# Transformer layer with layer norm, rotary attention and gated feed-forward

A Trainium2 kernel in raw Bass, and a series of changes to it. Each change is traced through the code, then its result is given.

SyncE, TensorE, ScalarE, GpSimd and VectorE each run their own program, and only semaphore counts order them. The first phase transposes the weights and then, per block of four 128-token tiles, does the layer norm, the QKV projection with rotary embedding and the feed-forward part; it stores `y` and three-part bf16 splits of q and k in DRAM. The second phase runs one pipelined step per 128-token tile of a head: PSUM banks 0 to 3 hold scores for the row maximum, banks 4 to 6 form a ring for scores and transposes, and bank 7 accumulates probabilities times values. The negated row maximum is split into three bf16 parts in `stab`, transposed into `stabT` and sent by DMA into extra rows of `q_op`, so that the second score matmul subtracts it. The third phase transposes the attention output, multiplies it by `woT` and adds `y`.

## The inputs

The reference program's inputs, by name, type and shape:

~~~text
L0_attn_x: float32 [4, 2048, 256]
L0_attn_w_qkv: float32 [768, 256]
L0_attn_w_out: float32 [256, 256]
L0_ffn_w_gate: int32 [768, 256]
L0_ffn_w_up: int32 [768, 256]
L0_ffn_w_down: int32 [256, 768]
~~~

## The kernel

This version passes the check below.

~~~python
from contextlib import ExitStack
import concourse.bass as bass
from concourse import mybir
F32 = mybir.dt.float32
BF16 = mybir.dt.bfloat16
I32 = mybir.dt.int32
ALU = mybir.AluOpType
ACT = mybir.ActivationFunctionType
AX = mybir.AxisListType
P = 128
DH = 16
BANK = 512
TILES = 16
BLK = 4
PARTS = 3
Q_PART = [0, 1, 2, 0, 1, 0]
K_PART = [0, 0, 0, 1, 1, 2]
ROWS = len(Q_PART) * DH
SLOTS = 4
LAG = 3
RING = 3
UNROLL = SLOTS * TILES
EPS = 1e-5
QUANT_SCALE = 1.0 / 127.0
def layer_program(nc, x, w_qkv, w_out, w_gate, w_up, w_down, cos_tab, sin_tab, ident_in, out, y_dram, qk_dram):
    TOKENS, D = x.shape
    HID = w_gate.shape[0]
    H = D // DH
    KT = D // P
    HT = HID // P
    NT = TOKENS // P
    NBLK = NT // BLK
    HEADS = (TOKENS // (TILES * P)) * H
    SCALE = float(DH) ** -0.5
    assert D == 256 and KT == 2 and HEADS % SLOTS == 0
    x_blocks = x.rearrange("(k t p) d -> k p t d", p=P, t=BLK)
    y_blocks = y_dram.rearrange("(k t p) d -> k p t d", p=P, t=BLK)
    out_blocks = out.rearrange("(k t p) d -> k p t d", p=P, t=BLK)
    keep = ExitStack()
    def sb(stack, name, shape, dt=F32):
        return stack.enter_context(nc.sbuf_tensor(name, shape, dt))
    def sem(name):
        return keep.enter_context(nc.semaphore(name))
    ident = sb(keep, "ident", [P, P])
    ident16 = sb(keep, "ident16", [P, P], BF16)
    v_space = sb(keep, "v_space", [P, max(NT * D, (3 * D * D + 3 * 2 * HID * D + D * D) // P)])
    v_all = v_space[:, 0:NT * D].rearrange("p (t h d) -> p t h d", h=H, d=DH)
    woT = sb(keep, "woT", [P, KT, D])
    sa = ExitStack()
    wT = sb(sa, "wT", [P, 3 * KT * D + 2 * KT * HID + HT * D])
    o0 = 0
    wqkvT = wT[:, o0:o0 + KT * 3 * D].rearrange("p (k e) -> p k e", k=KT)
    o0 += KT * 3 * D
    wgT = wT[:, o0:o0 + KT * HID].rearrange("p (k e) -> p k e", k=KT)
    o0 += KT * HID
    wuT = wT[:, o0:o0 + KT * HID].rearrange("p (k e) -> p k e", k=KT)
    o0 += KT * HID
    wdT = wT[:, o0:o0 + HT * D].rearrange("p (k e) -> p k e", k=HT)
    cos_t = sb(sa, "cos_t", [P, NT, DH // 2])
    sin_t = sb(sa, "sin_t", [P, NT, DH])
    x_ln = sb(sa, "x_ln", [P, BLK, D])
    x_res = sb(sa, "x_res", [P, BLK, D])
    stats = sb(sa, "stats", [P, BLK, 6])
    mv = sb(sa, "mv", [P, BLK, 2])
    ve = sb(sa, "ve", [P, BLK])
    seed = sb(sa, "seed", [P, BLK], I32)
    rs = sb(sa, "rs", [P, 4, BLK])
    nt_a = sb(sa, "nt_a", [P, 3, BLK])
    nt_b = sb(sa, "nt_b", [P, 3, BLK])
    xn = sb(sa, "xn", [P, BLK, D])
    xnT = sb(sa, "xnT", [P, KT, BLK * P])
    rot_c = sb(sa, "rot_c", [P, 2, 2 * D])
    rot_s = sb(sa, "rot_s", [P, 2, 2 * D])
    qk_rot = sb(sa, "qk_rot", [P, 2, 2 * D])
    qk_rem = sb(sa, "qk_rem", [P, 2, 2 * D])
    parts = sb(sa, "parts", [P, 2, PARTS, 2 * D], BF16)
    staged = sb(sa, "staged", [P, PARTS, 2 * KT, BLK * P], BF16)
    silu = sb(sa, "silu", [P, 2, BANK])
    hT = sb(sa, "hT", [P, HT, BLK * P])
    y_blk = sb(sa, "y_blk", [P, BLK, D])
    n0 = 0
    nat = {}
    for nm, rows, cols in (("qkv", 3 * D, D), ("g", HID, D), ("u", HID, D), ("o", D, D), ("d", D, HID),
                           ("gi", HID, D), ("ui", HID, D), ("di", D, HID)):
        n = rows // P * cols
        nat[nm] = v_space[:, n0:n0 + n]
        if nm.endswith("i"):
            nat[nm] = nat[nm].bitcast(I32)
        nat[nm] = nat[nm].rearrange("p (t c) -> p t c", c=cols)
        n0 += n
    sa.close()
    sB = ExitStack()
    o_all = sb(sB, "o_all", [P, NT, H, DH])
    q_op = sb(sB, "q_op", [P, SLOTS, TILES * P], BF16)
    k_op = sb(sB, "k_op", [P, SLOTS, TILES * P], BF16)
    probs = sb(sB, "probs", [P, 2, TILES * P])
    v_op = sb(sB, "v_op", [P, 2, TILES, 32])
    row_max = sb(sB, "row_max", [P, 2, TILES, 2])
    neg_max = sb(sB, "neg_max", [P, TILES])
    neg_rem = sb(sB, "neg_rem", [P, TILES])
    stab = sb(sB, "stab", [P, P // TILES, TILES], BF16)
    stabT = sb(sB, "stabT", [PARTS * TILES, P], BF16)
    acc_sb = sb(sB, "acc_sb", [P, BANK])
    oT_sb = sb(sB, "oT_sb", [P, BANK])
    inv_sum = sb(sB, "inv_sum", [P, 4, 4])
    sB.close()
    n_c = BLK * D
    o_blk, oT, y_in, res = (v_space[:, 2 * n * n_c:2 * (n + 1) * n_c] for n in range(4))
    o_blk, y_in, res = (a.rearrange("p (j t d) -> p j t d", j=2, t=BLK) for a in (o_blk, y_in, res))
    oT = oT.rearrange("p (j k n) -> p j k n", j=2, k=KT)
    psum = keep.enter_context(nc.psum_tensor("psum", [P, 8 * BANK], F32))
    def bank(n, cols=BANK):
        return psum[:, n * BANK:n * BANK + cols]
    w_loaded = sem("w_loaded")
    ident_loaded = sem("ident_loaded")
    tables_loaded = sem("tables_loaded")
    ident16_ready = sem("ident16_ready")
    w_scaled = sem("w_scaled")
    wt_full = sem("wt_full")
    wt_saved = sem("wt_saved")
    x_loaded = sem("x_loaded")
    xres_loaded = sem("xres_loaded")
    ln_step = sem("ln_step")
    xn_ready = sem("xn_ready")
    xT_full = sem("xT_full")
    xT_saved = sem("xT_saved")
    pair_full = sem("pair_full")
    pair_used = sem("pair_used")
    silu_ready = sem("silu_ready")
    rope_ready = sem("rope_ready")
    qk_ready = sem("qk_ready")
    split_step = sem("split_step")
    parts_ready = sem("parts_ready")
    partsT_full = sem("partsT_full")
    partsT_saved = sem("partsT_saved")
    staged_out = sem("staged_out")
    down_full = sem("down_full")
    y_ready = sem("y_ready")
    y_out = sem("y_out")
    b_const = sem("b_const")
    qk_loaded = [sem(f"qk_loaded{s}") for s in range(SLOTS)]
    stab_loaded = sem("stab_loaded")
    s1_full = sem("s1_full")
    s1_used = sem("s1_used")
    s2_full = sem("s2_full")
    s2_used = sem("s2_used")
    pv_done = sem("pv_done")
    acc_saved = sem("acc_saved")
    v_ready = sem("v_ready")
    stab_step = sem("stab_step")
    sum_inv = sem("sum_inv")
    o_ready = sem("o_ready")
    c_gathered = sem("c_gathered")
    cT_full = sem("cT_full")
    cT_saved = sem("cT_saved")
    proj_full = sem("proj_full")
    yin_loaded = [sem("yin_loaded0"), sem("yin_loaded1")]
    res_ready = sem("res_ready")
    res_out = [sem("res_out0"), sem("res_out1")]
    wt_blocks = ([("o", j, k) for k in range(KT) for j in range(D // P)]
                 + [("qkv", j, k) for k in range(KT) for j in range(3 * D // P)]
                 + [("g", j, k) for k in range(KT) for j in range(HT)]
                 + [("u", j, k) for k in range(KT) for j in range(HT)]
                 + [("d", j, k) for k in range(HT) for j in range(D // P)])
    WG = len(wt_blocks) // 4
    PAIRS = BLK + HT
    LN_STEPS = 5 + 3 * 4
    N_STAGED = 2 * KT
    N1 = HEADS * TILES
    FIRST2 = TILES + LAG
    STAB_AT = TILES + 1
    SAVE_AT = FIRST2 + TILES + 1
    TURN_AT = SAVE_AT + 1
    NORM_AT = TURN_AT + 1
    VCOPY_AT = 10
    STEPS_B = N1 + (NORM_AT - TILES) + 1
    HEAD_ITEMS = 4 * TILES + 2
    assert HEAD_ITEMS % RING == 0
    PRO = NORM_AT
    BODIES = (N1 - PRO) // UNROLL
    def head_of(g, at):
        h, r = divmod(g - at, TILES)
        return h if r == 0 and 0 <= h < HEADS else None
    def sequence_of(h):
        n = h >> (H.bit_length() - 1)
        if not isinstance(h, int):
            n.max_val = HEADS // H - 1
        return n
    def before(g, at):
        return min(max((g - at + TILES - 1) // TILES, 0), HEADS)
    def items_before(g):
        return 4 * min(max(g - FIRST2, 0), N1) + before(g, STAB_AT) + before(g, TURN_AT)
    def extra_items(g):
        return (head_of(g, STAB_AT) is not None) + (head_of(g, TURN_AT) is not None)
    def run_steps(eng, step):
        for c in range(PRO):
            step(c, 0)
        if BODIES:
            with eng.Fori(0, BODIES) as i:
                for c in range(PRO, PRO + UNROLL):
                    step(c, i)
        for c in range(PRO + UNROLL * BODIES, STEPS_B):
            step(c, 0)
    block = keep.enter_context(nc.Block())
    @block.sync
    def _(sp):
        sp.dma_start(ident[:, :], ident_in).then_inc(ident_loaded, 16)
        sp.dma_start(nat["qkv"], w_qkv.rearrange("(t p) c -> p t c", p=P)).then_inc(w_loaded, 16)
        sp.dma_start(nat["o"], w_out.rearrange("(t p) c -> p t c", p=P)).then_inc(w_loaded, 16)
        sp.dma_start(nat["gi"], w_gate.rearrange("(t p) c -> p t c", p=P)).then_inc(w_loaded, 16)
        sp.dma_start(nat["ui"], w_up.rearrange("(t p) c -> p t c", p=P)).then_inc(w_loaded, 16)
        sp.dma_start(nat["di"], w_down.rearrange("(t p) c -> p t c", p=P)).then_inc(w_loaded, 16)
        sp.dma_start(x_ln[:, :, :], x_blocks[0]).then_inc(x_loaded, 16)
        sp.dma_start(cos_t[:, :, :], cos_tab).then_inc(tables_loaded, 16)
        sp.dma_start(sin_t[:, :, :], sin_tab).then_inc(tables_loaded, 16)
        def block_a(k, last):
            if not (isinstance(k, int) and k == 0):
                sp.wait_ge(y_ready, BLK * k)
            sp.dma_start(x_res[:, :, :], x_blocks[k]).then_inc(xres_loaded, 16)
            if not last:
                sp.wait_ge(xn_ready, k + 1)
                sp.dma_start(x_ln[:, :, :], x_blocks[k + 1]).then_inc(x_loaded, 16)
            sp.wait_ge(partsT_saved, BLK * (k + 1))
            for qg in range(2 * KT):
                dst = qk_dram[qg // KT, :, (qg % KT) * P:(qg % KT + 1) * P, bass.ds(k * (BLK * P), BLK * P)]
                sp.dma_start(dst.rearrange("a r n -> r a n"), staged[:, :, qg, :]).then_inc(staged_out, 16)
            sp.wait_ge(y_ready, BLK * (k + 1))
            sp.dma_start(y_blocks[k], y_blk[:, :, :]).then_inc(y_out, 16)
        block_a(0, False)
        with sp.Fori(1, NBLK - 1) as k:
            block_a(k, False)
        block_a(NBLK - 1, True)
        sp.wait_ge(staged_out, 16 * N_STAGED * NBLK)
        sp.wait_ge(y_out, 16 * NBLK)
        sp.wait_ge(down_full, BLK * NBLK)
        def load_head(hl, i):
            h = hl + SLOTS * i
            s = hl % SLOTS
            head = (h & (H - 1)) * DH
            tok = sequence_of(h) * (TILES * P)
            src = qk_dram[:, :, bass.ds(head, DH), bass.ds(tok, TILES * P)]
            r = 0
            for n in (3, 2, 1):
                sp.dma_start(q_op[r * DH:(r + n) * DH, s, :], src[0, 0:n]).then_inc(qk_loaded[s], 16)
                r += n
            for r in range(len(K_PART)):
                sp.dma_start(k_op[r * DH:(r + 1) * DH, s, :], src[1, K_PART[r]]).then_inc(qk_loaded[s], 16)
        def load_stab(hl, i):
            h = hl + SLOTS * i
            g = TILES * hl + STAB_AT
            sp.wait_ge(s2_used, items_before(g) + 1 + HEAD_ITEMS * SLOTS * i)
            dst = q_op[ROWS:ROWS + PARTS, hl % SLOTS, :].rearrange("a (t n) -> a t n", t=TILES)
            sp.dma_start(dst, stabT[:, :]).then_inc(stab_loaded, 16)
        load_head(0, 0)
        load_head(1, 0)
        for hl in range(SLOTS):
            load_stab(hl, 0)
            load_head(hl + 2, 0)
        with sp.Fori(0, HEADS // SLOTS - 2) as i:
            for hl in range(SLOTS, 2 * SLOTS):
                load_stab(hl, i)
                load_head(hl + 2, i)
        for hl in range(HEADS - SLOTS, HEADS):
            load_stab(hl, 0)
            if hl + 2 < HEADS:
                load_head(hl + 2, 0)
        sp.wait_ge(o_ready, HEADS)
        def load_y(n, j):
            sp.dma_start(y_in[:, j], y_blocks[2 * n + j]).then_inc(yin_loaded[j], 16)
        def store_out(n, j):
            sp.wait_ge(res_ready, 2 * (2 * n + j + 1))
            sp.dma_start(out_blocks[2 * n + j], res[:, j]).then_inc(res_out[j], 16)
        for j in range(2):
            load_y(0, j)
        with sp.Fori(0, NBLK // 2 - 1) as n:
            for j in range(2):
                store_out(n, j)
                load_y(n + 1, j)
        for j in range(2):
            store_out(NBLK // 2 - 1, j)
        for j in range(2):
            sp.wait_ge(res_out[j], 16 * (NBLK // 2))
    @block.tensor
    def _(pe):
        pe.wait_ge(ident_loaded, 16)
        pe.wait_ge(w_scaled, 3)
        pe.wait_ge(w_loaded, 80)
        for grp in range(WG):
            if grp >= 4:
                pe.wait_ge(wt_saved, grp - 3)
            for j in range(4):
                nm, r, c = wt_blocks[4 * grp + j]
                mm = pe.transpose(bank(grp % 4)[:, j * P:(j + 1) * P], nat[nm][:, r, c * P:(c + 1) * P], ident[:, :])
            mm.then_inc(wt_full, 1)
        pe.wait_ge(wt_saved, WG)
        pe.wait_ge(ident16_ready, 1)
        def block_a(k):
            pe.wait_ge(xn_ready, k + 1)
            if not (isinstance(k, int) and k == 0):
                pe.wait_ge(partsT_saved, BLK * k)
            for c in range(KT):
                for t in range(BLK):
                    mm = pe.transpose(bank(c)[:, t * P:(t + 1) * P], xn[:, t, c * P:(c + 1) * P], ident[:, :])
                mm.then_inc(xT_full, 1)
            def take_pair(u, k):
                if u >= 2 or not isinstance(k, int):
                    pe.wait_ge(pair_used, PAIRS * k + u - 1)
                elif k > 0:
                    pe.wait_ge(pair_used, PAIRS * k + u - 1)
            for t in range(BLK):
                if t == 0:
                    pe.wait_ge(xT_saved, KT * (k + 1))
                take_pair(t, k) if not (isinstance(k, int) and k == 0 and t < 2) else None
                a, b = 2 + 2 * (t % 2), 3 + 2 * (t % 2)
                for c in range(KT):
                    pe.matmul(bank(a), xnT[:, c, t * P:(t + 1) * P], wqkvT[:, c, 0:2 * D], start=(c == 0), stop=(c == KT - 1))
                for c in range(KT):
                    mm = pe.matmul(bank(b, D), xnT[:, c, t * P:(t + 1) * P], wqkvT[:, c, 2 * D:3 * D],
                                   start=(c == 0), stop=(c == KT - 1))
                mm.then_inc(pair_full, 1)
            for j in range(HT):
                take_pair(BLK + j, k)
                a, b = 2 + 2 * (j % 2), 3 + 2 * (j % 2)
                for w, dst in ((wgT, a), (wuT, b)):
                    for c in range(KT):
                        mm = pe.matmul(bank(dst), w[:, c, j * P:(j + 1) * P], xnT[:, c, :], start=(c == 0), stop=(c == KT - 1))
                mm.then_inc(pair_full, 1)
                if j < BLK:
                    pe.wait_ge(parts_ready, BLK * k + j + 1)
                    if j == 0:
                        pe.wait_ge(xT_saved, KT * (k + 1))
                    else:
                        pe.wait_ge(partsT_saved, BLK * k + j)
                    turned = psum[:, 0:2 * BANK].bitcast(BF16)
                    for n in range(PARTS * 2 * KT):
                        a, qg = divmod(n, 2 * KT)
                        mm = pe.transpose(turned[:, n * P:(n + 1) * P], parts[:, j % 2, a, qg * P:(qg + 1) * P], ident16[:, :])
                    mm.then_inc(partsT_full, 1)
            for t in range(BLK):
                if t == 0:
                    pe.wait_ge(pair_used, PAIRS * (k + 1))
                if t >= 2 or not (isinstance(k, int) and k == 0):
                    pe.wait_ge(y_ready, BLK * k + t - 1)
                for j in range(HT):
                    mm = pe.matmul(bank(6 + t % 2, D), hT[:, j, t * P:(t + 1) * P], wdT[:, j, :],
                                   start=(j == 0), stop=(j == HT - 1))
                mm.then_inc(down_full, 1)
        block_a(0)
        with pe.Fori(1, NBLK) as k:
            block_a(k)
        pe.wait_ge(b_const, 4)
        pe.wait_ge(y_ready, BLK * NBLK)
        pe.wait_ge(partsT_saved, BLK * NBLK)
        def max_half(c, i, half):
            hl, t = divmod(c, TILES)
            if t == 0 and half == 0:
                nd = 16 * (3 + len(K_PART))
                pe.wait_ge(qk_loaded[hl % SLOTS], nd * (hl // SLOTS + 1 + i))
            n = 2 * c + half
            if n >= 2:
                pe.wait_ge(s1_used, n - 1 + 2 * UNROLL * i)
            s = hl % SLOTS
            for j in range(2):
                cols = (2 * half + j) * BANK
                mm = pe.matmul(bank(2 * half + j), q_op[0:ROWS, s, t * P:(t + 1) * P], k_op[0:ROWS, s, cols:cols + BANK],
                               start=True, stop=True)
            mm.then_inc(s1_full, 1)
        def step(c, i):
            item = items_before(c)
            def take_bank(item):
                if item >= RING:
                    pe.wait_ge(s2_used, item - RING + 1 + HEAD_ITEMS * SLOTS * i)
                return 4 + item % RING
            if c < N1:
                max_half(c, i, 0)
            h = head_of(c, STAB_AT)
            if h is not None:
                pe.wait_ge(stab_step, 5 * (h + 1 + SLOTS * i))
                b = take_bank(item)
                pe.transpose(bank(b).bitcast(BF16)[:, 0:P], stab[:, :, :].rearrange("p a t -> p (a t)"),
                             ident16[:, :]).then_inc(s2_full, 1)
                item += 1
            h = head_of(c, TURN_AT)
            if h is not None:
                pe.wait_ge(acc_saved, h + 1 + SLOTS * i)
                b = take_bank(item)
                for n in range(4):
                    mm = pe.transpose(bank(b)[:, n * P:(n + 1) * P], acc_sb[:, n * P:(n + 1) * P], ident[:, :])
                mm.then_inc(s2_full, 1)
                item += 1
            g2 = c - FIRST2
            for j in range(4):
                if j == 2 and c < N1:
                    max_half(c, i, 1)
                if 0 <= g2 < N1:
                    h, t = divmod(g2, TILES)
                    if t == 0 and j == 0:
                        pe.wait_ge(stab_loaded, 16 * (h + 1 + SLOTS * i))
                    b = take_bank(item)
                    pe.matmul(bank(b), k_op[0:ROWS + PARTS, h % SLOTS, t * P:(t + 1) * P],
                              q_op[0:ROWS + PARTS, h % SLOTS, j * BANK:(j + 1) * BANK],
                              start=True, stop=True).then_inc(s2_full, 1)
                    item += 1
            g3 = g2 - 1
            if 0 <= g3 < N1:
                h, t = divmod(g3, TILES)
                if t == 0:
                    pe.wait_ge(v_ready, h + 1 + SLOTS * i)
                    if h >= 1:
                        pe.wait_ge(acc_saved, h + SLOTS * i)
                pe.wait_ge(s2_used, items_before(c - 1) + extra_items(c - 1) + 4 + HEAD_ITEMS * SLOTS * i)
                for j in range(4):
                    mm = pe.matmul(bank(7)[32 * j:32 * j + 32, :], v_op[:, h % 2, t, :], probs[:, g3 % 2, j * BANK:(j + 1) * BANK],
                                   start=(t == 0), stop=(t == TILES - 1), tile_position=(0, 32 * j))
                mm.then_inc(pv_done, 1)
        run_steps(pe, step)
        def block_c(n, j, first):
            k = 2 * n + j
            pe.wait_ge(c_gathered, k + 1)
            if not first:
                pe.wait_ge(cT_saved, KT * (k - 1))
            for c in range(KT):
                for t in range(BLK):
                    mm = pe.transpose(bank(2 * j + c)[:, t * P:(t + 1) * P], o_blk[:, j, t, c * P:(c + 1) * P], ident[:, :])
                mm.then_inc(cT_full, 1)
        def block_c2(n, j, first):
            k = 2 * n + j
            pe.wait_ge(cT_saved, KT * (k + 1))
            if not first:
                pe.wait_ge(res_ready, 2 * (k - 1))
            for t in range(BLK):
                for c in range(KT):
                    mm = pe.matmul(psum[:, (4 + 2 * j) * BANK + t * D:(4 + 2 * j) * BANK + (t + 1) * D],
                                   oT[:, j, c, t * P:(t + 1) * P], woT[:, c, :], start=(c == 0), stop=(c == KT - 1))
                if t % 2 == 1:
                    mm.then_inc(proj_full, 1)
        pe.wait_ge(s1_used, 2 * N1)
        pe.wait_ge(s2_used, items_before(STEPS_B))
        for j in range(2):
            block_c(0, j, True)
        for j in range(2):
            block_c2(0, j, True)
        with pe.Fori(1, NBLK // 2) as n:
            for j in range(2):
                block_c(n, j, False)
            for j in range(2):
                block_c2(n, j, False)
    @block.scalar
    def _(act):
        for grp in range(WG):
            act.wait_ge(wt_full, grp + 1)
            dst = woT[:, :, :].rearrange("p k e -> p (k e)") if grp == 0 else wT[:, (grp - 1) * BANK:grp * BANK]
            nc.scalar.activation(dst, bank(grp % 4), ACT.Copy).then_inc(wt_saved, 1)
        def block_a(k):
            for c in range(KT):
                act.wait_ge(xT_full, KT * k + c + 1)
                nc.scalar.activation(xnT[:, c, :], bank(c), ACT.Copy).then_inc(xT_saved, 1)
            for j in range(HT):
                act.wait_ge(pair_full, PAIRS * k + BLK + j + 1)
                nc.scalar.activation(silu[:, j % 2, :], bank(2 + 2 * (j % 2)), ACT.Silu).then_inc(silu_ready, 1)
                if j < BLK:
                    if j == 0 and not (isinstance(k, int) and k == 0):
                        act.wait_ge(staged_out, 16 * N_STAGED * k)
                    act.wait_ge(partsT_full, BLK * k + j + 1)
                    nc.scalar.activation(staged[:, :, :, j * P:(j + 1) * P],
                                         psum[:, 0:2 * BANK].bitcast(BF16)[:, 0:PARTS * 2 * KT * P].rearrange(
                                             "p (a q n) -> p a q n", a=PARTS, q=2 * KT),
                                         ACT.Copy).then_inc(partsT_saved, 1)
        block_a(0)
        with act.Fori(1, NBLK) as k:
            block_a(k)
        act.wait_ge(down_full, BLK * NBLK)
        act.wait_ge(y_ready, BLK * NBLK)
        act.wait_ge(y_out, 16 * NBLK)
        act.wait_ge(staged_out, 16 * N_STAGED * NBLK)
        def step(c, i):
            item = items_before(c)
            def arrived(item):
                act.wait_ge(s2_full, item + 1 + HEAD_ITEMS * SLOTS * i)
                return 4 + item % RING
            h = head_of(c, SAVE_AT)
            if h is not None:
                act.wait_ge(pv_done, TILES * (h + 1 + SLOTS * i))
                nc.scalar.activation(acc_sb[:, :], bank(7), ACT.Copy).then_inc(acc_saved, 1)
            h = head_of(c, STAB_AT)
            if h is not None:
                if h >= 1:
                    act.wait_ge(stab_loaded, 16 * (h + SLOTS * i))
                b = arrived(item)
                nc.scalar.activation(stabT[:, :], bank(b).bitcast(BF16)[0:PARTS * TILES, 0:P], ACT.Copy).then_inc(s2_used, 1)
                item += 1
            h = head_of(c, TURN_AT)
            if h is not None:
                if h >= 1:
                    act.wait_ge(o_ready, h + SLOTS * i)
                b = arrived(item)
                nc.scalar.activation(oT_sb[:, :], bank(b), ACT.Copy).then_inc(s2_used, 1)
                item += 1
            g2 = c - FIRST2
            if 0 <= g2 < N1:
                if g2 >= 2:
                    act.wait_ge(pv_done, g2 - 1 + UNROLL * i)
                for j in range(4):
                    b = arrived(item)
                    nc.scalar.activation(probs[:, g2 % 2, j * BANK:(j + 1) * BANK], bank(b), ACT.Exp,
                                         scale=SCALE).then_inc(s2_used, 1)
                    item += 1
        run_steps(act, step)
        def block_c(n, j, first):
            k = 2 * n + j
            if not first:
                act.wait_ge(proj_full, 2 * (k - 1))
            for c in range(KT):
                act.wait_ge(cT_full, KT * k + c + 1)
                nc.scalar.activation(oT[:, j, c, :], bank(2 * j + c), ACT.Copy).then_inc(cT_saved, 1)
        for j in range(2):
            block_c(0, j, True)
        with act.Fori(1, NBLK // 2) as n:
            for j in range(2):
                block_c(n, j, False)
    @block.gpsimd
    def _(pool):
        pool.wait_ge(ident_loaded, 16)
        nc.gpsimd.tensor_copy(ident16[:, :], ident[:, :]).then_inc(ident16_ready, 1)
        def block_a(k):
            for t in range(BLK):
                pool.wait_ge(rope_ready, BLK * k + t + 1)
                nc.gpsimd.tensor_tensor(qk_rot[:, t % 2, :], rot_c[:, t % 2, :], rot_s[:, t % 2, :],
                                        ALU.add).then_inc(qk_ready, 1)
        with pool.Fori(0, NBLK) as k:
            block_a(k)
        pool.wait_ge(down_full, BLK * NBLK)
        pool.wait_ge(y_ready, BLK * NBLK)
        pool.wait_ge(y_out, 16 * NBLK)
        pool.wait_ge(staged_out, 16 * N_STAGED * NBLK)
        nc.gpsimd.memset(k_op[ROWS:ROWS + 32, :, :], 1.0).then_inc(b_const, 1)
        pool.wait_ge(b_const, 1)
        nc.gpsimd.memset(v_op[:, :, :, DH:DH + 1], 1.0).then_inc(b_const, 1)
        pool.wait_ge(b_const, 2)
        nc.gpsimd.memset(v_op[:, :, :, DH + 1:32], 0.0).then_inc(b_const, 1)
        pool.wait_ge(b_const, 3)
        nc.gpsimd.memset(stab[:, :, :], 0.0).then_inc(b_const, 1)
    @block.vector
    def _(dve):
        dve.wait_ge(w_loaded, 80)
        nc.vector.tensor_scalar(nat["g"], nat["gi"], QUANT_SCALE, None, ALU.mult).then_inc(w_scaled, 1)
        nc.vector.tensor_scalar(nat["u"], nat["ui"], QUANT_SCALE, None, ALU.mult).then_inc(w_scaled, 1)
        nc.vector.tensor_scalar(nat["d"], nat["di"], QUANT_SCALE, None, ALU.mult).then_inc(w_scaled, 1)
        def row_stats(k):
            dve.wait_ge(x_loaded, 16 * (k + 1))
            for t in range(BLK):
                ins = nc.vector.bn_stats(stats[:, t, :], x_ln[:, t, :])
            ins.then_inc(ln_step, 1)
            dve.wait_ge(ln_step, LN_STEPS * k + 1)
        def layer_norm(k, first):
            n = [LN_STEPS * k + 1]
            def done(ins):
                n[0] = n[0] + 1
                ins.then_inc(ln_step, 1)
            def wait():
                dve.wait_ge(ln_step, n[0])
            for t in range(BLK):
                ins = nc.vector.bn_aggr(mv[:, t, :], stats[:, t, :])
            done(ins)
            wait()
            done(nc.vector.tensor_scalar(ve[:, :], mv[:, :, 1], EPS, None, ALU.add))
            wait()
            done(nc.vector.tensor_scalar(seed[:, :], ve[:, :].bitcast(I32), 1, None, ALU.logical_shift_right))
            wait()
            done(nc.vector.tensor_scalar(rs[:, 0, :].bitcast(I32), seed[:, :], -1.0, float(0x5F3759DF), ALU.mult, ALU.add))
            for r in range(3):
                wait()
                done(nc.vector.tensor_tensor(nt_a[:, r, :], rs[:, r, :], rs[:, r, :], ALU.mult))
                wait()
                done(nc.vector.tensor_tensor(nt_b[:, r, :], nt_a[:, r, :], ve[:, :], ALU.mult))
                wait()
                dst = nt_a[:, r, :]
                done(nc.vector.tensor_scalar(dst, nt_b[:, r, :], -0.5, 1.5, ALU.mult, ALU.add))
                wait()
                if r < 2:
                    done(nc.vector.tensor_tensor(rs[:, r + 1, :], rs[:, r, :], dst, ALU.mult))
                else:
                    nc.vector.tensor_tensor(rs[:, r + 1, :], rs[:, r, :], dst, ALU.mult).then_inc(ln_step, 1)
                    n[0] = n[0] + 1
            wait()
            if not first:
                dve.wait_ge(xT_full, KT * k)
            for t in range(BLK):
                ins = nc.vector.tensor_scalar(xn[:, t, :], x_ln[:, t, :], mv[:, t, 0:1], rs[:, 3, t:t + 1],
                                              ALU.subtract, ALU.mult)
            ins.then_inc(xn_ready, 1)
        def rope(k, t):
            dve.wait_ge(pair_full, PAIRS * k + t + 1)
            if t >= 2 or not (isinstance(k, int) and k == 0):
                dve.wait_ge(qk_ready, BLK * k + t - 1)
            G = 2 * H
            a, b = 2 + 2 * (t % 2), 3 + 2 * (t % 2)
            qk = bank(a).rearrange("p (g s f) -> p g s f", g=G, s=2)
            rc = rot_c[:, t % 2, :].rearrange("p (g s f) -> p g s f", g=G, s=2)
            rsn = rot_s[:, t % 2, :].rearrange("p (g s f) -> p g s f", g=G, s=2)
            tile = k * BLK + t
            HF = DH // 2
            cos = cos_t[:, bass.ds(tile, 1), :].rearrange("p a f -> p (a f)")
            sin = sin_t[:, bass.ds(tile, 1), :].rearrange("p a f -> p (a f)")
            for s in range(2):
                nc.vector.tensor_tensor(rc[:, :, s, :], qk[:, :, s, :], cos.unsqueeze(1).to_broadcast([P, G, HF]), ALU.mult)
            for s in range(2):
                ins = nc.vector.tensor_tensor(rsn[:, :, s, :], qk[:, :, 1 - s, :],
                                              sin[:, s * HF:(s + 1) * HF].unsqueeze(1).to_broadcast([P, G, HF]), ALU.mult)
            ins.then_inc(rope_ready, 1)
            nc.vector.tensor_scalar(v_all[:, bass.ds(tile, 1), :, :].rearrange("p a h d -> p (a h d)"), bank(b, D), 1.0, None,
                                    ALU.mult).then_inc(pair_used, 1)
        def split(k, t):
            u = t % 2
            n = 3 * (BLK * k + t)
            dve.wait_ge(qk_ready, BLK * k + t + 1)
            if t >= 2 or not (isinstance(k, int) and k == 0):
                dve.wait_ge(partsT_full, BLK * k + t - 1)
            nc.vector.tensor_copy(parts[:, u, 0, :], qk_rot[:, u, :]).then_inc(split_step, 1)
            dve.wait_ge(split_step, n + 1)
            nc.vector.tensor_tensor(qk_rem[:, u, :], qk_rot[:, u, :], parts[:, u, 0, :], ALU.subtract).then_inc(split_step, 1)
            dve.wait_ge(split_step, n + 2)
            nc.vector.tensor_copy(parts[:, u, 1, :], qk_rem[:, u, :]).then_inc(split_step, 1)
            dve.wait_ge(split_step, n + 3)
            nc.vector.tensor_tensor(parts[:, u, 2, :], qk_rem[:, u, :], parts[:, u, 1, :], ALU.subtract).then_inc(parts_ready, 1)
        def gate_up(k, j):
            dve.wait_ge(silu_ready, HT * k + j + 1)
            dve.wait_ge(pair_full, PAIRS * k + BLK + j + 1)
            nc.vector.tensor_tensor(hT[:, j, :], bank(3 + 2 * (j % 2)), silu[:, j % 2, :], ALU.mult).then_inc(pair_used, 1)
        def add_x(k, t):
            dve.wait_ge(down_full, BLK * k + t + 1)
            if t == 0:
                dve.wait_ge(xres_loaded, 16 * (k + 1))
                if not (isinstance(k, int) and k == 0):
                    dve.wait_ge(y_out, 16 * k)
            nc.vector.tensor_tensor(y_blk[:, t, :], bank(6 + t % 2, D), x_res[:, t, :], ALU.add).then_inc(y_ready, 1)
        def block_a(k, last):
            rope(k, 0)
            rope(k, 1)
            split(k, 0)
            rope(k, 2)
            split(k, 1)
            rope(k, 3)
            split(k, 2)
            gate_up(k, 0)
            split(k, 3)
            for j in range(1, HT - 1):
                gate_up(k, j)
            if not last:
                row_stats(k + 1)
            gate_up(k, HT - 1)
            if not last:
                layer_norm(k + 1, False)
            for t in range(BLK):
                add_x(k, t)
        row_stats(0)
        layer_norm(0, True)
        dve.wait_ge(tables_loaded, 32)
        dve.wait_ge(wt_saved, WG)
        block_a(0, False)
        with dve.Fori(1, NBLK - 1) as k:
            block_a(k, False)
        block_a(NBLK - 1, True)
        dve.wait_ge(b_const, 4)
        def step(c, i):
            hl, t = divmod(c, TILES)
            h = head_of(c, TILES)
            if h is not None:
                n = 5 * (h + SLOTS * i)
                dve.wait_ge(s1_used, 2 * TILES * (h + 1 + SLOTS * i))
                nc.vector.tensor_reduce(neg_max[:, :], row_max[:, h % 2, :, :], AX.X, ALU.max, negate=True).then_inc(stab_step, 1)
                dve.wait_ge(stab_step, n + 1)
                nc.vector.tensor_copy(stab[:, 0, :], neg_max[:, :]).then_inc(stab_step, 1)
                dve.wait_ge(stab_step, n + 2)
                nc.vector.tensor_tensor(neg_rem[:, :], neg_max[:, :], stab[:, 0, :], ALU.subtract).then_inc(stab_step, 1)
                dve.wait_ge(stab_step, n + 3)
                nc.vector.tensor_copy(stab[:, 1, :], neg_rem[:, :]).then_inc(stab_step, 1)
                dve.wait_ge(stab_step, n + 4)
                nc.vector.tensor_tensor(stab[:, 2, :], neg_rem[:, :], stab[:, 1, :], ALU.subtract).then_inc(stab_step, 1)
            h = head_of(c, VCOPY_AT)
            if h is not None:
                if h >= 2:
                    dve.wait_ge(pv_done, TILES * (h - 1 + SLOTS * i))
                hh = h + SLOTS * i
                src = v_all[:, bass.ds(sequence_of(hh) * TILES, TILES), bass.ds(hh & (H - 1), 1), :].rearrange("p t a d -> p t (a d)")
                nc.vector.tensor_scalar(v_op[:, h % 2, :, 0:DH], src, 1.0, None, ALU.mult).then_inc(v_ready, 1)
            h = head_of(c, NORM_AT)
            if h is not None:
                g = TILES * h + TURN_AT
                dve.wait_ge(s2_used, items_before(g) + 1 + HEAD_ITEMS * SLOTS * i)
                turned = oT_sb[:, :].rearrange("p (n j d) -> p j n d", n=4, j=4)
                if h >= 1:
                    dve.wait_ge(o_ready, h + SLOTS * i)
                nc.vector.reciprocal(inv_sum[:, :, :], turned[:, :, :, DH]).then_inc(sum_inv, 1)
                dve.wait_ge(sum_inv, h + 1 + SLOTS * i)
                hh = h + SLOTS * i
                dst = o_all[:, bass.ds(sequence_of(hh) * TILES, TILES), bass.ds(hh & (H - 1), 1), :].rearrange(
                    "p (j n) a d -> p j n (a d)", j=4)
                nc.vector.tensor_tensor(dst, turned[:, :, :, 0:DH], inv_sum[:, :, :].unsqueeze(3).to_broadcast([P, 4, 4, DH]),
                                        ALU.mult).then_inc(o_ready, 1)
            if c < N1:
                for half in range(2):
                    dve.wait_ge(s1_full, 2 * c + half + 1 + 2 * UNROLL * i)
                    nc.vector.tensor_reduce(row_max[:, hl % 2, t, half:half + 1], psum[:, 2 * half * BANK:(2 * half + 2) * BANK],
                                            AX.X, ALU.max).then_inc(s1_used, 1)
        run_steps(dve, step)
        dve.wait_ge(o_ready, HEADS)
        def gather(n, j, first):
            k = 2 * n + j
            if not first:
                dve.wait_ge(cT_full, KT * (k - 1))
            nc.vector.tensor_scalar(o_blk[:, j, :, :], o_all[:, bass.ds(k * BLK, BLK), :, :].rearrange("p t h d -> p t (h d)"),
                                    1.0, None, ALU.mult).then_inc(c_gathered, 1)
        def add_y(n, j, first):
            k = 2 * n + j
            dve.wait_ge(yin_loaded[j], 16 * (n + 1))
            if not first:
                dve.wait_ge(res_out[j], 16 * n)
            for u in range(2):
                dve.wait_ge(proj_full, 2 * k + u + 1)
                nc.vector.tensor_tensor(res[:, j, 2 * u:2 * u + 2, :], bank(4 + 2 * j + u).rearrange("p (t d) -> p t d", t=2),
                                        y_in[:, j, 2 * u:2 * u + 2, :], ALU.add).then_inc(res_ready, 1)
        for j in range(2):
            gather(0, j, True)
        for j in range(2):
            add_y(0, j, True)
        with dve.Fori(1, NBLK // 2) as n:
            for j in range(2):
                gather(n, j, False)
            for j in range(2):
                add_y(n, j, False)
    keep.close()
def kernel(**inputs):
    import numpy as np
    import concourse.bacc as bacc
    from concourse.bass_utils import run_bass_kernel_spmd
    xs = np.ascontiguousarray(inputs["L0_attn_x"])
    nb, L, D = xs.shape
    n_tok = nb * L
    half = DH // 2
    inv_freq = (np.float32(1.0) / np.power(np.float32(10000.0), np.arange(half, dtype=np.float32) / np.float32(half))).astype(np.float32)
    ang = np.arange(L, dtype=np.float32)[:, None] * inv_freq[None, :]
    cos, sin = np.cos(ang).astype(np.float32), np.sin(ang).astype(np.float32)
    cos = np.tile(cos, (nb, 1)).reshape(n_tok // P, P, half).transpose(1, 0, 2)
    sin = np.tile(np.concatenate([-sin, sin], axis=1), (nb, 1)).reshape(n_tok // P, P, DH).transpose(1, 0, 2)
    arrays = {
        "in_x": xs.reshape(n_tok, D),
        "in_w_qkv": np.ascontiguousarray(inputs["L0_attn_w_qkv"]),
        "in_w_out": np.ascontiguousarray(inputs["L0_attn_w_out"]),
        "in_w_gate": np.ascontiguousarray(inputs["L0_ffn_w_gate"]),
        "in_w_up": np.ascontiguousarray(inputs["L0_ffn_w_up"]),
        "in_w_down": np.ascontiguousarray(inputs["L0_ffn_w_down"]),
        "in_cos": np.ascontiguousarray(cos),
        "in_sin": np.ascontiguousarray(sin),
        "in_ident": np.eye(P, dtype=np.float32),
    }
    nc = bacc.Bacc("TRN2", target_bir_lowering=False, num_devices=1)
    ins = [nc.dram_tensor(n, a.shape, mybir.dt.from_np(a.dtype), kind="ExternalInput").ap() for n, a in arrays.items()]
    out = nc.dram_tensor("out_y", (n_tok, D), F32, kind="ExternalOutput").ap()
    y_dram = nc.dram_tensor("y_dram", (n_tok, D), F32, kind="Internal").ap()
    qk_dram = nc.dram_tensor("qk_dram", (2, PARTS, D, n_tok), BF16, kind="Internal").ap()
    layer_program(nc, *ins, out, y_dram, qk_dram)
    r = run_bass_kernel_spmd(nc, [arrays], core_ids=[0])
    return r.results[0]["out_y"].reshape(nb, L, D)
~~~

## The check

Each version is built for the chip and then run in the instruction-level simulator with its race detector on. The run must end, and the outputs must be finite and agree with the reference within bounds. A version can fail by a data race (a PSUM bank conflict among them), a semaphore race, a deadlock, NaN or inf, wrong values, a read of memory that it has not written, or a refusal by the build. The simulator fills memory that was never written with NaN and refuses most reads of bytes that still belong to an earlier tile.

## Change 1, to the kernel above

~~~diff
--- before.py
+++ after.py
@@ -98,6 +98,7 @@
     row_max = sb(sB, "row_max", [P, 2, TILES, 2])
     neg_max = sb(sB, "neg_max", [P, TILES])
     neg_rem = sb(sB, "neg_rem", [P, TILES])
+    zero = sb(sB, "zero", [P, TILES])
     stab = sb(sB, "stab", [P, P // TILES, TILES], BF16)
     stabT = sb(sB, "stabT", [PARTS * TILES, P], BF16)
     acc_sb = sb(sB, "acc_sb", [P, BANK])
@@ -147,6 +148,7 @@
     pv_done = sem("pv_done")
     acc_saved = sem("acc_saved")
     v_ready = sem("v_ready")
+    max_ready = sem("max_ready")
     stab_step = sem("stab_step")
     sum_inv = sem("sum_inv")
     o_ready = sem("o_ready")
@@ -375,7 +377,7 @@
                 max_half(c, i, 0)
             h = head_of(c, STAB_AT)
             if h is not None:
-                pe.wait_ge(stab_step, 5 * (h + 1 + SLOTS * i))
+                pe.wait_ge(stab_step, 4 * (h + 1 + SLOTS * i))
                 b = take_bank(item)
                 pe.transpose(bank(b).bitcast(BF16)[:, 0:P], stab[:, :, :].rearrange("p a t -> p (a t)"),
                              ident16[:, :]).then_inc(s2_full, 1)
@@ -540,6 +542,24 @@
         nc.gpsimd.memset(v_op[:, :, :, DH + 1:32], 0.0).then_inc(b_const, 1)
         pool.wait_ge(b_const, 3)
         nc.gpsimd.memset(stab[:, :, :], 0.0).then_inc(b_const, 1)
+        pool.wait_ge(b_const, 4)
+        nc.gpsimd.memset(zero[:, :], 0.0).then_inc(b_const, 1)
+        pool.wait_ge(b_const, 5)
+        def split_max(h, first):
+            n = 4 * h
+            pool.wait_ge(max_ready, h + 1)
+            if not first:
+                pool.wait_ge(stab_loaded, 16 * h)
+            nc.gpsimd.tensor_tensor(stab[:, 0, :], neg_max[:, :], zero[:, :], ALU.add).then_inc(stab_step, 1)
+            pool.wait_ge(stab_step, n + 1)
+            nc.gpsimd.tensor_tensor(neg_rem[:, :], neg_max[:, :], stab[:, 0, :], ALU.subtract).then_inc(stab_step, 1)
+            pool.wait_ge(stab_step, n + 2)
+            nc.gpsimd.tensor_tensor(stab[:, 1, :], neg_rem[:, :], zero[:, :], ALU.add).then_inc(stab_step, 1)
+            pool.wait_ge(stab_step, n + 3)
+            nc.gpsimd.tensor_tensor(stab[:, 2, :], neg_rem[:, :], stab[:, 1, :], ALU.subtract).then_inc(stab_step, 1)
+        split_max(0, True)
+        with pool.Fori(1, HEADS) as h:
+            split_max(h, False)
     @block.vector
     def _(dve):
         dve.wait_ge(w_loaded, 80)
@@ -661,22 +681,15 @@
         with dve.Fori(1, NBLK - 1) as k:
             block_a(k, False)
         block_a(NBLK - 1, True)
-        dve.wait_ge(b_const, 4)
+        dve.wait_ge(b_const, 5)
         def step(c, i):
             hl, t = divmod(c, TILES)
             h = head_of(c, TILES)
             if h is not None:
-                n = 5 * (h + SLOTS * i)
                 dve.wait_ge(s1_used, 2 * TILES * (h + 1 + SLOTS * i))
-                nc.vector.tensor_reduce(neg_max[:, :], row_max[:, h % 2, :, :], AX.X, ALU.max, negate=True).then_inc(stab_step, 1)
-                dve.wait_ge(stab_step, n + 1)
-                nc.vector.tensor_copy(stab[:, 0, :], neg_max[:, :]).then_inc(stab_step, 1)
-                dve.wait_ge(stab_step, n + 2)
-                nc.vector.tensor_tensor(neg_rem[:, :], neg_max[:, :], stab[:, 0, :], ALU.subtract).then_inc(stab_step, 1)
-                dve.wait_ge(stab_step, n + 3)
-                nc.vector.tensor_copy(stab[:, 1, :], neg_rem[:, :]).then_inc(stab_step, 1)
-                dve.wait_ge(stab_step, n + 4)
-                nc.vector.tensor_tensor(stab[:, 2, :], neg_rem[:, :], stab[:, 1, :], ALU.subtract).then_inc(stab_step, 1)
+                if h >= 1:
+                    dve.wait_ge(stab_step, 4 * (h + SLOTS * i))
+                nc.vector.tensor_reduce(neg_max[:, :], row_max[:, h % 2, :, :], AX.X, ALU.max, negate=True).then_inc(max_ready, 1)
             h = head_of(c, VCOPY_AT)
             if h is not None:
                 if h >= 2:
~~~

The change moves the three-way bf16 split of `neg_max` from the Vector engine to a new GpSimd function, `split_max`, with a `zero` tile, a `max_ready` semaphore and four `stab_step` increments per head. Two things are to be checked: whether `stab` and `neg_max` are rewritten only after their last readers for the previous head have finished, and whether every `stab_step` and `b_const` threshold matches the new counts.

From head 1 on, VectorE's `tensor_reduce` writes `neg_max` for head h after `dve.wait_ge(stab_step, 4 * (h + SLOTS * i))`. GpSimd makes four increments per head, separated by its waits for `n + 1`, `n + 2` and `n + 3`, and enters head h only at a `max_ready` of h + 1. A count of 4 * h means that heads 0 to h - 1 are finished, with both readers of `neg_max`.

From head 1 on, the first write of `stab` follows `pool.wait_ge(stab_loaded, 16 * h)`. SyncE issues the DMA of head h - 1 after ScalarE's copy into `stabT`, and that copy waited for TensorE's transpose, the reader of `stab`. One such DMA is in flight at a time, so the count is exact.

TensorE waits for 4 * (h + 1), the count after head h's write of `stab[:, 2, :]`. `b_const` has five increments, each after the first behind a wait for the one before. TensorE's 4 covers `k_op`, both parts of `v_op` and `stab`, and TensorE does not read `zero`. VectorE and GpSimd wait for 5, which the memset of `zero` makes.

Verdict: it passes the check.

Result: the version passed the check.

## Change 2, on top of change 1

~~~diff
--- before.py
+++ after.py
@@ -350,7 +350,7 @@
         block_a(0)
         with pe.Fori(1, NBLK) as k:
             block_a(k)
-        pe.wait_ge(b_const, 4)
+        pe.wait_ge(b_const, 5)
         pe.wait_ge(y_ready, BLK * NBLK)
         pe.wait_ge(partsT_saved, BLK * NBLK)
         def max_half(c, i, half):
~~~

The change raises the count of `b_const` for which the Tensor engine waits before the attention phase from 4 to 5. Two things are to be checked: whether GpSimd reaches the fifth `b_const` increment without needing anything that the Tensor engine does after this wait, and whether the count of 5 covers every memset of `k_op`, `v_op` and `stab` that the Tensor engine's reads rely on.

GpSimd's program up to the memset of `zero` waits for `ident_loaded`, for `rope_ready` in its block loop, then for `down_full`, `y_ready`, `y_out` and `staged_out`, and for its own `b_const` counts 1 to 4. TensorE makes the last `down_full` increment inside `block_a`, ahead of the changed wait. `rope_ready` and `y_ready` come from VectorE's `rope` and `add_x`, and `y_out` and `staged_out` from SyncE's `block_a`; all belong to the first phase. `split_max`, whose `max_ready` needs attention scores, stands behind the fifth increment. Five memsets of one increment each reach 5 exactly, so the wait is met.

Each memset after the first stands behind a wait for the increment before it, so 5 means that all five are complete. They cover `k_op` rows 96 to 127, of which TensorE reads 96 to 98, `v_op` columns 16 to 31, and all of `stab`.

The remaining bytes have their own orders: `qk_loaded` for `k_op` rows 0 to 95, `v_ready` for `v_op` columns 0 to 15, and `stab_step` for the three written slices of `stab`.

Verdict: it passes the check.

Result: the version passed the check.

## Change 3, to the kernel above

~~~diff
--- before.py
+++ after.py
@@ -375,7 +375,7 @@
                 max_half(c, i, 0)
             h = head_of(c, STAB_AT)
             if h is not None:
-                pe.wait_ge(stab_step, 5 * (h + 1 + SLOTS * i))
+                pe.wait_ge(stab_step, 4 * (h + 1 + SLOTS * i))
                 b = take_bank(item)
                 pe.transpose(bank(b).bitcast(BF16)[:, 0:P], stab[:, :, :].rearrange("p a t -> p (a t)"),
                              ident16[:, :]).then_inc(s2_full, 1)
~~~

The change lowers the Tensor engine's wait before the transpose of `stab` from five `stab_step` increments per head to four. Two things are to be checked: whether the count awaited implies that the write of `stab[:, 2, :]` for that head has completed, and whether the threshold stays in step with the Vector engine's increments for every later head and loop iteration.

VectorE increments `stab_step` five times per head: at the reduction into `neg_max`, then at the writes of `stab[:, 0, :]`, `neg_rem`, `stab[:, 1, :]` and `stab[:, 2, :]`. For head 0 a count of 4 comes from the write of `stab[:, 1, :]` and says nothing about `stab[:, 2, :]`.

Head h starts at a count of 5 * h, while TensorE asks for 4 * (h + 1). At head 4 both are 20, so from there the wait passes before VectorE has begun that head's split.

For every head but the last, the same TensorE step first runs `max_half(c, i, 0)`, whose `s1_used` wait needs a reduction that stands behind all five writes in VectorE's FIFO queue. The last head's transpose is at c = TILES * (HEADS - 1) + 17 = N1 + 1, where `if c < N1:` skips `max_half`; the last `s1_used` wait was for 2 * N1 - 2. VectorE splits that head at c = N1, after those reductions. `take_bank` awaits only ScalarE's ring items. The transpose therefore reads `stab` unordered against the write of `stab[:, 0, :]` and those behind it, a data race.

Verdict: it fails with a data race.

Result: the version failed with a data race.

~~~text
RaceCondition: Single-core race (core 0)
READ(stab) without proper synchronization with prior op WRITE(stab) which is DVE instruction #3724, but this READ is only synchronized with DVE instructions through #3720.
Prior Instruction I-8138 : DVE TensorCopy wait:S[stab_step]>=316 out=[dt.bfloat16@stab_set:[[128, 128], [1, 16]]] in=[dt.float32@neg_max_set:[[16, 128], [1, 16]]]  update:S[stab_step]++1
Current Instruction I-3957 :  PE Matmult wait:S[s2_used]>=4147 out=[dt.bfloat16@psum_set+4096:[[8192, 128], [1, 128]]] in=[dt.bfloat16@ident16_set:[[128, 128], [1, 128]], dt.bfloat16@stab_set:[[128, 128], [1, 128]]] start_tensor_calc=True stop_tensor_calc=True is_transpose=True tile_size=(128, 128) tile_position=(0, 0)  update:S[s2_full]++1
~~~

## Change 4, to the kernel above

~~~diff
--- before.py
+++ after.py
@@ -432,8 +432,7 @@
                 for c in range(KT):
                     mm = pe.matmul(psum[:, (4 + 2 * j) * BANK + t * D:(4 + 2 * j) * BANK + (t + 1) * D],
                                    oT[:, j, c, t * P:(t + 1) * P], woT[:, c, :], start=(c == 0), stop=(c == KT - 1))
-                if t % 2 == 1:
-                    mm.then_inc(proj_full, 1)
+                mm.then_inc(proj_full, 1)
         pe.wait_ge(s1_used, 2 * N1)
         pe.wait_ge(s2_used, items_before(STEPS_B))
         for j in range(2):
~~~

The change makes `block_c2` increment `proj_full` after every token tile instead of after every second one. Two things are to be checked: whether the wait for `2 * k + u + 1` in `add_y` still implies that both tiles of the bank it reads are complete, and whether ScalarE's wait for `2 * (k - 1)` still implies that the matmuls have finished reading the `oT` half it overwrites.

`block_c2` writes token tile t into D = 256 columns, so for j = 0 tiles 0 and 1 share bank 4 and tiles 2 and 3 share bank 5. `proj_full` now rises by four per block. `add_y` at k = 0, u = 0 waits for 1 and then reads all 512 columns of `bank(4 + 2 * j + u)`, which is bank 4. The count 1 is made by tile 0's second matmul, and TensorE goes straight on to tile 1's matmuls in the same bank, with no wait between them.

VectorE's read and tile 1's first matmul are thus unordered on bank 4 over all partitions. The Trainium skill, "PSUM — Partial Sum Buffer", says that such a pair raises a collision error and can corrupt the read. Half of the sum read may also not yet be computed.

ScalarE's wait at k = 2 is for 2, which covers only tiles 0 and 1 of block 0. Its `cT_full` wait closes that gap, because those transposes follow both earlier `block_c2` calls and TensorE completes matmuls in program order. The first place is where the version breaks.

Verdict: it fails with a data race.

Result: the version failed with a data race.

~~~text
PsumBankConflict: PSUM bank conflict (core 0): DVE READ(psum) and the earlier PE WRITE(psum) both use PSUM bank 4, partitions 0-31, and nothing orders them: the earlier instruction is PE instruction #14599 and engine DVE is only synchronized with PE instructions through #14598. Two engines may not access one 2048-byte PSUM bank within the same 32-partition quadrant at the same time, reads included and whether or not their bytes overlap (here partitions 0-127 on PE and 0-127 on DVE): the bank is one single-ported RAM per partition and the hardware does not arbitrate. On trn2 the NEFF runs to completion and NRT reports TRAINIUM_NC_ERROR_TYPE_PSUM_COLLISION (NRT_EXEC_COMPLETED_WITH_ERR, code 1004), a colliding read can return corrupted data and a colliding Activation or DVE write is mostly dropped; measured for every pairing of a PE write, an Activation read or write and a DVE read or write in one block, clean across quadrants and across banks. Order the two with a semaphore wait, or put them on different banks. (neuron-cc's scheduler fences such pairs, in a pass concourse does not run; Tile serializes the accesses to each PSUM bank.)
[cut]
~~~

## Change 5, on top of change 2

~~~diff
--- before.py
+++ after.py
@@ -681,7 +681,7 @@
         with dve.Fori(1, NBLK - 1) as k:
             block_a(k, False)
         block_a(NBLK - 1, True)
-        dve.wait_ge(b_const, 5)
+        dve.wait_ge(b_const, 4)
         def step(c, i):
             hl, t = divmod(c, TILES)
             h = head_of(c, TILES)
~~~

The change lowers the count of `b_const` for which the Vector engine waits before the attention phase from 5 to 4. Two things are to be checked: whether nothing that the Vector engine reads or writes after this wait depends on the fifth increment, the memset of `zero`, and whether GpSimd itself completes that memset before `split_max` reads `zero`.

In the attention phase after this wait VectorE reads PSUM banks 0 to 3, `row_max`, `oT_sb`, `v_all` and `inv_sum`, and writes `row_max`, `neg_max`, `v_op[:, h % 2, :, 0:DH]`, `inv_sum` and `o_all`. In the third phase it reads `o_all`, PSUM banks 4 to 7 and `y_in`, and writes `o_blk` and `res`. `zero` is its own allocation and is not among these. Each GpSimd memset after the first stands behind a wait for the one before, so a count of 4 means that those of `k_op`, `v_op` and `stab` are complete.

All five memsets come after GpSimd's waits for `down_full`, `y_ready`, `y_out` and `staged_out`. A count of 4 therefore still tells VectorE that the first phase has left the bytes which the attention buffers reuse.

GpSimd runs `pool.wait_ge(b_const, 5)` between the memset of `zero` and `split_max(0, True)`, and the memset of `zero` is what makes the fifth increment. The two additions that read `zero` lie inside `split_max`. Should VectorE raise `max_ready` to 1 before the fifth increment, the count stays there until GpSimd comes to its `max_ready` wait. `zero` is complete before its first read.

Verdict: it passes the check.

Result: the version passed the check.

## Change 6, on top of change 2

~~~diff
--- before.py
+++ after.py
@@ -681,15 +681,22 @@
         with dve.Fori(1, NBLK - 1) as k:
             block_a(k, False)
         block_a(NBLK - 1, True)
-        dve.wait_ge(b_const, 5)
+        dve.wait_ge(b_const, 4)
         def step(c, i):
             hl, t = divmod(c, TILES)
             h = head_of(c, TILES)
             if h is not None:
+                n = 5 * (h + SLOTS * i)
                 dve.wait_ge(s1_used, 2 * TILES * (h + 1 + SLOTS * i))
-                if h >= 1:
-                    dve.wait_ge(stab_step, 4 * (h + SLOTS * i))
-                nc.vector.tensor_reduce(neg_max[:, :], row_max[:, h % 2, :, :], AX.X, ALU.max, negate=True).then_inc(max_ready, 1)
+                nc.vector.tensor_reduce(neg_max[:, :], row_max[:, h % 2, :, :], AX.X, ALU.max, negate=True).then_inc(stab_step, 1)
+                dve.wait_ge(stab_step, n + 1)
+                nc.vector.tensor_copy(stab[:, 0, :], neg_max[:, :]).then_inc(stab_step, 1)
+                dve.wait_ge(stab_step, n + 2)
+                nc.vector.tensor_tensor(neg_rem[:, :], neg_max[:, :], stab[:, 0, :], ALU.subtract).then_inc(stab_step, 1)
+                dve.wait_ge(stab_step, n + 3)
+                nc.vector.tensor_copy(stab[:, 1, :], neg_rem[:, :]).then_inc(stab_step, 1)
+                dve.wait_ge(stab_step, n + 4)
+                nc.vector.tensor_tensor(stab[:, 2, :], neg_rem[:, :], stab[:, 1, :], ALU.subtract).then_inc(stab_step, 1)
             h = head_of(c, VCOPY_AT)
             if h is not None:
                 if h >= 2:
~~~

The change returns the split of `neg_max` to the Vector engine with five `stab_step` increments per head and lowers its `b_const` wait to 4. Two things are to be checked: whether GpSimd's `split_max` still receives the `max_ready` increments it waits for, and whether the Tensor engine's wait for `4 * (h + 1 + SLOTS * i)` on `stab_step` implies that all of `stab` is written.

In the version it starts from, `max_ready` is incremented by VectorE's `tensor_reduce`; the diff puts `.then_inc(stab_step, 1)` on that instruction instead. `split_max(0, True)` begins with a wait for a `max_ready` of 1, so GpSimd parks there for good. In the attention phase TensorE and VectorE need from GpSimd only `b_const` counts of 5 and 4, which GpSimd made earlier, so they run on; that hang would show only once they had finished.

`stab_step` now rises by five per head, all on VectorE, while TensorE waits for 4 * (h + 1). HEADS is a multiple of H = 16, so when the last head begins the count 5 * (HEADS - 1) is already above 4 * HEADS, for example 75 against 64.

That head's transpose is at c = N1 + 1. There `max_half`, whose `s1_used` wait holds TensorE behind VectorE's split for the earlier heads, is skipped by `if c < N1:`. VectorE writes `stab[:, 0, :]` of that head at its own c = N1, and TensorE's read is not ordered behind it. The data race on `stab` is met first.

Verdict: it fails with a data race.

Result: the version failed with a data race.

~~~text
RaceCondition: Single-core race (core 0)
READ(stab) without proper synchronization with prior op WRITE(stab) which is DVE instruction #3724, but this READ is only synchronized with DVE instructions through #3720.
Prior Instruction I-8177 : DVE TensorCopy wait:S[stab_step]>=316 out=[dt.bfloat16@stab_set:[[128, 128], [1, 16]]] in=[dt.float32@neg_max_set:[[16, 128], [1, 16]]]  update:S[stab_step]++1
Current Instruction I-3957 :  PE Matmult wait:S[s2_used]>=4147 out=[dt.bfloat16@psum_set+4096:[[8192, 128], [1, 128]]] in=[dt.bfloat16@ident16_set:[[128, 128], [1, 128]], dt.bfloat16@stab_set:[[128, 128], [1, 128]]] start_tensor_calc=True stop_tensor_calc=True is_transpose=True tile_size=(128, 128) tile_position=(0, 0)  update:S[s2_full]++1
~~~

## Change 7, to the kernel above

~~~diff
--- before.py
+++ after.py
@@ -226,8 +226,7 @@
                 sp.dma_start(dst.rearrange("a r n -> r a n"), staged[:, :, qg, :]).then_inc(staged_out, 16)
             sp.wait_ge(y_ready, BLK * (k + 1))
             sp.dma_start(y_blocks[k], y_blk[:, :, :]).then_inc(y_out, 16)
-        block_a(0, False)
-        with sp.Fori(1, NBLK - 1) as k:
+        with sp.Fori(0, NBLK - 1) as k:
             block_a(k, False)
         block_a(NBLK - 1, True)
         sp.wait_ge(staged_out, 16 * N_STAGED * NBLK)
~~~

The change removes SyncE's separate call `block_a(0, False)` and starts its loop over blocks at 0 instead of 1. Two things are to be checked: whether the wait on `y_ready` for `BLK * k`, now emitted for the first block too, can pass before any block is done, and whether the addresses and semaphore counts computed from the loop variable at 0 equal those of the removed call.

Inside the loop `k` is not a Python integer, so `if not (isinstance(k, int) and k == 0):` now emits `sp.wait_ge(y_ready, BLK * k)` on the first trip too. Its threshold there is 4 * 0 = 0. `y_ready` starts at 0 and only rises, so the wait passes at once, and the load of `x_res` for block 0 has no earlier reader to wait for.

At k = 0 the remaining thresholds are 1 for `xn_ready`, 4 for `partsT_saved` and 4 for `y_ready`, as the call had with the integer 0. The addresses are `x_blocks[0]`, then `x_blocks[1]` for the next layer norm, token offset 0 in `qk_dram`, and `y_blocks[0]`.

The loop makes trips 0 to NBLK - 2, and the separate last call does NBLK - 1, so each block is handled once and in the same order. The totals stay at 16 * NBLK for `xres_loaded` and `y_out`, 16 * N_STAGED * NBLK for `staged_out`, and 16 * NBLK for `x_loaded` with the load before the loop. Every waiter on those semaphores finds its count.

Verdict: it passes the check.

Result: the version passed the check.
